# A change to a kernel

A Trainium2 kernel in Tile. Each change is traced through the code before it is run; then its result is given, and at the end why.

## The inputs

The reference program's inputs, by name, type and shape:

~~~text
x: float32 [4, 256, 48, 48]
L0_conv_w_qkv: float32 [1536, 256]
L0_conv_w_out: float32 [256, 512]
L0_conv_b_out: float32 [256]
L1_conv_w_h1: float32 [256, 1, 11, 3]
L1_conv_w_v1: float32 [256, 1, 3, 11]
L1_conv_w_h2: float32 [256, 1, 11, 3]
L1_conv_w_v2: float32 [256, 1, 3, 11]
L1_conv_bn_gamma: float32 [256]
L1_conv_bn_beta: float32 [256]
L1_conv_bn_mean: float32 [256]
L1_conv_bn_var: float32 [256]
L2_conv_theta_w: float32 [64, 256]
L2_conv_theta_b: float32 [64]
L2_conv_phi_w: float32 [64, 256]
L2_conv_phi_b: float32 [64]
L2_conv_g_w: float32 [64, 256]
L2_conv_g_b: float32 [64]
L2_conv_W_w: float32 [256, 64]
L2_conv_W_b: float32 [256]
L2_conv_bn_gamma: float32 [256]
L2_conv_bn_beta: float32 [256]
L3_conv_attn_w1: float32 [64, 256]
L3_conv_attn_w2: float32 [256, 64]
L3_conv_refine_w: float32 [256, 1, 3, 3]
L3_conv_refine_b: float32 [256]
~~~

## The kernel

This version passes the check below. Parts that the changes do not touch are left out, as marked.

~~~python
from contextlib import ExitStack
from itertools import chain
import concourse.bass as bass
import concourse.tile as tile
from concourse import mybir
from concourse.masks import make_identity
from concourse._compat import with_exitstack
F32 = mybir.dt.float32
AF = mybir.ActivationFunctionType
ALU = mybir.AluOpType
AX = mybir.AxisListType
P = 128
HW = 48
N = HW * HW
NK = 2
HEADS = 8
D = 64
NPAIR = HEADS // 2
JB = N // P
SL = 384
NSL = N // SL
# ... lines 22 to 25 left out
GN_EPS = 1e-5
BN_EPS = 1e-5
IN_EPS = 1e-5
SLOPE = 0.01
AS = 16
GRID = 13
PAD = 6
V_BOUT, V_G1, V_B1, V_M1, V_V1, V_WB, V_G2, V_B2, V_RB = range(9)
def _taps():
    at = set()
# ... lines 36 to 44 left out
    for _ in gen:
# ... lines 46 to 50 left out
L2C = NSL // 2
HALF = N // 2
LW = 2 * SL // P
SHIFT = {
# ... lines 55 to 61 left out
):
    nc = tc.nc
    B = x.shape[0]
    ctx = ExitStack()
    cpool = ctx.enter_context(tc.tile_pool(name="const", bufs=1))
    xpool = ctx.enter_context(tc.tile_pool(name="x", bufs=1))
    small = ctx.enter_context(tc.tile_pool(name="small", bufs=2))
# ... lines 69 to 72 left out
    def sc_tile():
        return ps_sc.tile([P, 2, 512], F32, tag="sc", name="sc")
    def pj_tile():
        return ps_pj.tile([P, 512], F32, tag="pj", name="pj")
    xv = x.rearrange("b (k p) n -> p k b n", p=P)
    ov = out.rearrange("b (k p) n -> p k b n", p=P)
    NX = B - 1
# ... lines 80 to 83 left out
    def load_x(b):
        parts = 3 if b == 0 else 1
        for i in range(parts):
            cols = slice(i * N // parts, (i + 1) * N // parts)
            for k in range(NK):
                eng = nc.scalar if b == 0 and k else nc.sync
# ... lines 90 to 93 left out
    vec = cpool.tile([P, 9, NK], F32, name="vec")
# ... lines 95 to 109 left out
    w2 = cpool.tile([D, NK * P], F32, name="w2")
# ... lines 111 to 119 left out
    mwy = cpool.tile([P, B, NK, 2], F32, name="mwy")
# ... lines 121 to 144 left out
    bst = cpool.tile([P, NK, B * NSL, 6], F32, name="bst")
    def rsqrt(o, i):
        nc.gpsimd.tensor_tensor(o, i, mhalf[:, : i.shape[1]], ALU.pow)
    GN_TICKS = NSL + 4
    of_k, clock = {}, {"t": -1}
    def gn(b, res, halves=range(NK), slices=range(NSL), first=False, placed=False):
# ... lines 151 to 181 left out
        def inverse():
            ps = columns()
            nc.tensor.matmul(ps[:, 0:NK], lhsT=gmat, rhs=res["sq"], start=True, stop=True)
            gv = small.tile([P, NK], F32, tag="gn_gv", name="gn_gv")
            nc.vector.tensor_scalar(gv, ps[:, 0:NK], GN_EPS, None, ALU.add)
            res["rs_"] = small.tile([P, NK], F32, tag="gn_rs", name="gn_rs", bufs=6)
            rsqrt(res["rs_"], gv)
# ... lines 189 to 229 left out
    rpool = main.enter_context(tc.tile_pool(name="rinv", bufs=1))
    lp = main.enter_context(tc.tile_pool(name="l1", bufs=1))
    HALVES = (slice(0, D), slice(D, P))
    def scores(u, j):
        ps = sc_tile()
# ... lines 235 to 246 left out
    def value(u, j, h):
        v = u["of"]["v"]
# ... lines 249 to 281 left out
    def total(u):
        ab = [pj_tile()[:, :SL] for _ in range(2)]
        for h, c in enumerate(HALVES):
            for r, out in zip(HALVES, ab):
                nc.tensor.matmul(
                    out[c], lhsT=ones[r], rhs=u["acc"][r, h, :], start=True, stop=True
                )
        if "shift" in u["of"]:
            rows = [op.tile([P, SL + 1], F32, tag="o", name="row")[:, :SL] for _ in ab]
        else:
            row = hpool.tile([P, 2, SL], F32, tag="half", name="row")
            rows = [row[:, i, :] for i in range(2)]
        for i in range(2):
            nc.scalar.copy(rows[i], ab[i])
        u["l6"] = small.tile([P, 2, LW], F32, tag="l6", name="l6")
        for c in HALVES:
            for i in range(2):
                nc.sync.dma_start(
                    u["l6"][c, i, :],
                    rows[i][c.start : c.start + 1, :].rearrange("o (p w) -> o p w", w=LW),
                )
# ... lines 303 to 320 left out
    def take(u):
        u["raw"] = rpool.tile([P, 2, SL], F32, tag="raw", name="raw")
        nc.scalar.copy(u["raw"], u["av"][:, :, :SL])
    def fold(u, eng):
        u["sum"] = u["o"]()
        eng.tensor_add(u["sum"], u["raw"][:, 0, :], u["raw"][:, 1, :])
    def divide(u, eng):
        o = u["sum"]
        eng.tensor_mul(o, o, u["rinv"])
        if "shift" in u["of"]:
            eng.tensor_scalar(o, o, u["of"]["shift"], None, ALU.add)
    def total_here(u):
        ps = pj_tile()
        for h, c in enumerate(HALVES):
# ... lines 335 to 337 left out
        u["l"] = ps
    def note(u):
        two = small.tile([P, 2], F32, tag="two", name="two")
        nc.vector.tensor_reduce(two[:, 0:1], u["l"][:, :SL], AX.X, ALU.add)
# ... lines 342 to 348 stand in the diff
        for _, fn in taps_due[:n]:
            fn()
        del taps_due[:n]
    FREE = 10**6
    EVICTED = (1, 2, 3, 4)
    AT_TOTAL, AT_FOLD, AT_INVERT, AT_DIVIDE, AT_AFTER = 3, 2, 5, 9, 11
    def last(u, t):
        take(u)
# ... lines 357 to 364 stand in the diff
                (fills, AT_TOTAL, lambda: total(u)), (due, AT_FOLD, lambda: fold(u, nc.gpsimd)),
                (due, AT_INVERT, lambda: invert(u)),
                (due, AT_DIVIDE, lambda: divide(u, nc.gpsimd)),
            ]
            after = AT_AFTER
        todo += [(fills, after, fn) for fn in u["after"]]
        for when, dt, fn in todo:
            when.setdefault(t + dt, []).append(fn)
    def attend(phases):
        groups = []
        for units, work, others in phases:
            for slot, fns in work.items():
                fills.setdefault(len(groups) + slot, []).extend(fns)
            st = {"others": [[gen, n, a, z, 0, 0] for gen, n, a, z in others], "at": 0}
            groups += [(u, g, st) for u in units for g in range(NG)]
        prev = None
        def lanes(some, st, t, ends):
            for lane in some:
                gen, n, a, z, done, ready = lane
                until = -(-n * (st["at"] + 1 - a) // (z - a))
                clock["final"] = final = st["at"] == z - 1
                while final or (done < until and t >= ready and not ends):
                    wait = next(gen, None)
                    if wait is None:
# ... lines 389 to 391 left out
        def do(table, t, which=lambda rank: True):
            jobs = [job if isinstance(job, tuple) else (5, job) for job in table.pop(t, ())]
            table[t] = [job for job in jobs if not which(job[0])]
            for rank, fn in sorted((job for job in jobs if which(job[0])), key=lambda job: job[0]):
                fn()
                if rank in EVICTED:
                    take_taps(1)
        for t, (u, g, st) in enumerate(groups):
            for j in range(g * G, (g + 1) * G):
                scores(u, j)
            do(fills, t, lambda rank: rank < 1)
            if prev is not None:
                add_up(*prev)
            do(due, t)
            ends = prev is not None and prev[1] == NG - 1
# ... lines 407 to 410 left out
            do(fills, t)
# ... lines 412 to 414 left out
            if prev is not None:
# ... lines 416 to 426 left out
        last(pu, len(groups))
        for t in sorted(set(due) | set(fills)):
            do(fills, t)
            do(due, t)
    wqv = wqkv.rearrange("(k p) (t c) -> p k t c", p=P, t=3)
    def project(b, norm, pair):
# ... lines 433 to 435 left out
        at = {}
# ... lines 437 to 445 left out
        def norms():
            w = at["w"]
            ps = pj_tile()
# ... lines 449 to 455 left out
            for k in range(NK):
                nc.scalar.activation(
                    w[:, k], w[:, k], AF.Identity, scale=norm["rs"][:, k : k + 1]
# ... lines 459 to 471 left out
        def qk(s, t):
            cols = slice(s * SL, (s + 1) * SL)
            to = pair["qk"[t]][:, cols]
# ... lines 475 to 521 left out
        def scale():
            n2 = small.tile([P, 2], F32, tag="n2", name="n2")
            nc.vector.tensor_reduce(n2, at["ss"], AX.X, ALU.add)
            nc.vector.tensor_scalar(n2, n2, 1e-24, None, ALU.max)
            rn = small.tile([P, 2], F32, tag="rn", name="rn")
            rsqrt(rn, n2)
            at["rn"] = rn
# ... lines 529 to 576 left out
            "scale": 1.0, "of": pair, "o": o_tile,
# ... lines 578 to 630 left out
    TURNS, ROUND, ROUND_TURNS = (2, 2, 3, 5, 6, 8), -1, (2, 4, 6, 8)
    def paced(gen):
        at, count, wait, turns = -9, 0, 0, TURNS
        while True:
            t, slot = clock["t"], clock["slot"]
            count = count if t == at else 0
# ... lines 637 to 639 left out
            if not clock["final"] and (t < at + wait or count >= most):
# ... lines 641 to 643 left out
            if wait is None:
                return
            at, count = t, count + 1
# ... lines 647 to 704 left out
    def strips(b, k, norm, res):
# ... lines 706 to 724 left out
        for n, taps in enumerate(ROUNDS):
# ... lines 726 to 729 left out
            to = bufs[(n + 1) % 3][:, :, 0]
            if last:
                res["acc"] = lp.tile([P, AS, AS], F32, tag="l1acc", name="l1acc")
                to = res["acc"].rearrange("p r c -> p (r c)")
# ... lines 734 to 739 left out
    def strips_pe(b, k, norm, res):
# ... lines 741 to 747 left out
        parts = wo.rearrange("p c n -> p (c n)").rearrange(
# ... lines 749 to 806 left out
    def gated(b, k, norm, res):
        acc = res["acc"]
        gate = lp.tile([P, AS, AS], F32, tag="gate", name="gate")
# ... lines 810 to 813 left out
        nc.scalar.activation(gate, acc, AF.Exp, bias=nb1[:, k : k + 1], scale=-1.0)
        yield 1
        nc.vector.tensor_scalar(gate, gate, 1.0, None, ALU.add)
        nc.vector.reciprocal(gate, gate)
        nc.vector.tensor_scalar(acc, gate, norm["nb"][:, k : k + 1], None, ALU.mult)
        nc.vector.tensor_scalar(
            gate, gate, norm["rs"][:, k : k + 1], 1.0, ALU.mult, ALU.add
# ... lines 821 to 823 left out
        up = gate.unsqueeze(3).to_broadcast([P, AS, AS, 3])
# ... lines 825 to 831 left out
    def project2(b, norm, s2):
        at = {}
        def start():
# ... lines 835 to 838 left out
            ps = pj_tile()
# ... lines 840 to 853 left out
            w = wqp.tile([P, NK, 3, P], F32, tag="w", name="w2")
            w = w.rearrange("p k t o -> p k (t o)")[:, :, : 3 * D]
            w = w.rearrange("p k (t d) -> p k t d", d=D)
            for k in range(NK):
                nc.scalar.activation(
                    w[:, k], w2c[:, k], AF.Identity, scale=norm["rs"][:, k : k + 1]
# ... lines 860 to 870 left out
        def both(s):
            ps = pj_tile()[:, :SL]
# ... lines 873 to 883 left out
            c = s % L2C
            nc.scalar.activation(
                s2["q"][HALVES[s // L2C], c * SL : (c + 1) * SL], ps[theta], AF.Identity,
                bias=at["bias"][theta, 0:1],
            )
        def g(s):
            ps = pj_tile()
# ... lines 891 to 898 left out
            nc.scalar.copy(
# ... lines 900 to 903 left out
                fetch(s + 2)
        return start, [[(1, lambda s=s: both(s)), (2, lambda s=s: g(s))] for s in range(NSL)]
    Y = {}
    def y_of(b):
# ... lines 908 to 915 stand in the diff
                nc.tensor.matmul(
                    out[cc], lhsT=Ww[r, c0 : c0 + D],
                    rhs=y_of(b)[r, c * SL : (c + 1) * SL], start=True, stop=True,
                )
        return [(c, ab[0]), (c + L2C, ab[1])]
# ... lines 921 to 931 stand in the diff
    def tap_matrices():
        xs = xsp.tile([P, NK, SL + 1], F32, tag="xs", name="taps3")
        xs = xs.rearrange("p k s -> p (k s)")[:, : NK * 3 * 4 * 32]
        made["taps3"] = taps3 = xs.rearrange("p (k d j o) -> p k d j o", k=NK, d=3, j=4)
        nc.gpsimd.memset(xs, 0.0)
        yield 1
        for (j, q), dc in SHIFT.items():
            r = slice(32 * q, 32 * q + 32)
            for k in range(NK):
                w = rfw[r, j, k, :].rearrange("p (d c) -> p d c", c=3)[:, :, dc : dc + 1]
                nc.gpsimd.tensor_tensor(
                    taps3[r, k, :, j, :],
                    ident[r, 32 * q : 32 * q + 32].unsqueeze(1).to_broadcast([32, 3, 32]),
                    w.to_broadcast([32, 3, 32]), ALU.mult,
                )
            yield 1
    def sample_means(b):
        for k in range(NK):
            nc.vector.bn_aggr(
                mwy[:, b, k, :],
                bst[:, k, b * NSL : (b + 1) * NSL, :].rearrange("p s f -> p (s f)"),
            )
    norms0 = [{} for _ in range(B)]
    norms1 = [{} for _ in range(B)]
    norms2 = [{"mv": mx[:, b]} for b in range(B)]
    pairs = [[{"p": p} for p in range(NPAIR)] for _ in range(B)]
    twos = [{} for _ in range(B)]
    def l1_all(b):
# ... lines 960 to 963 left out
        for _ in range(NSL - 1):
# ... lines 965 to 967 left out
        for _ in range(6):
# ... lines 969 to 973 left out
        for k in range(NK):
# ... lines 975 to 983 left out
            if k == 0:
                for s in range(NSL):
                    nc.vector.bn_stats(norm2["st"][:, k, s, :], X[b][:, k, s * SL : (s + 1) * SL])
# ... lines 987 to 989 left out
    def l1_last(b, ahead):
        norm, norm2 = norms1[b], norms2[b]
        res = [{} for _ in range(NK)]
# ... lines 993 to 996 left out
        def stats(k):
            for s in range(NSL):
                nc.vector.bn_stats(norm2["st"][:, k, s, :], X[b][:, k, s * SL : (s + 1) * SL])
# ... lines 1000 to 1021 left out
    l1 = [paced(l1_all(b)) for b in range(NX)]
    ahead = gn(B - 1, norms1[B - 1])
    lanes = l1_last(B - 1, ahead)
    def part(gen, n, last):
        while n > 0 or last:
            wait = next(gen, None)
            if wait is None:
# ... lines 1029 to 1034 left out
    def follow(start, slices, norm):
# ... lines 1036 to 1040 left out
        for c in range(L2C):
            while clock["t"] in taken:
                yield 1
            for _, fn in slices[c] + slices[c + L2C]:
                fn()
            yield 1
    def spread(work, fns, slots):
        for i, fn in enumerate(fns):
            work.setdefault(slots[i * len(slots) // len(fns)], []).append(fn)
# ... lines 1050 to 1052 left out
    def receive(s):
        cols = slice(s * SL, (s + 1) * SL)
        nc.sync.dma_start(X[NX][:, :, cols], xv[:, :, NX, cols])
# ... lines 1056 to 1062 left out
    for i, (b, p) in enumerate(order):
        work, others = {}, []
        if i + 1 < len(order):
            new = projs[i + 1]
            work[0] = [new["start"]]
            for s in range(NCH):
                work[NG * s + AT_CHUNK] = new["chunk"](s)
            for slot, fn in zip((n - 5, n - 3, n - 2, n - 1), new["scale"]):
                work[slot] = [fn]
            if i + 2 < len(order):
                work[n // 2] = [projs[i + 2]["prefetch"]]
                work[NG * (NCH - 1) + AT_CHUNK].append(projs[i + 2]["norms"])
        else:
            start, slices = project2(0, norms2[0], twos[0])
            work[1] = [start]
            for s in range(NSL):
                work[NG * s + AT_CHUNK] = slices[s]
        if (b, p) == (2, 0):
            for s in range(NSL):
                work.setdefault(s, []).append(lambda s=s: send(s))
                work.setdefault(s + NG, []).append(lambda s=s: receive(s))
        if (b, p) == (0, 0):
            for c in range(1, NX):
                work.setdefault(10 * c, []).append(lambda c=c: load_x(c))
            others.append((tap_weights(), WEIGHT_TICKS, 2, n - 2))
        if b > 0:
            end = n - 2 if p == NPAIR - 1 else n + 1
            others.append((l1[b - 1], FREE, 2 if p == 0 else 0, end))
        if (b, p) == (B - 1, NPAIR - 1):
            others.append((part(ahead, L1_AHEAD, False), L1_AHEAD, n - L1_AHEAD - 3, n))
        if p == 1 and b + 1 < B:
            others.append((gn(b + 1, norms0[b + 1], placed=True), NSL + 1, 0, n - 3 * NG))
        phases.append(([l0_unit(b, p, c, pairs[b][p]) for c in range(NCH)], work, others))
    n = L2C * NG
    for b in range(B):
        work, others = {}, []
        def stats(b, c):
            return [lambda k=k: w_stats(b, k, c) for k in range(NK)]
        if b > 0:
            spread(work, stats(b - 1, 1), [4, 5])
            spread(work, stats(b - 1, 2), [13, 14])
        if b + 1 < B:
            spread(work, stats(b, 0), [22, 23])
            start, slices = project2(b + 1, norms2[b + 1], twos[b + 1])
            if b + 2 < B:
                work[AT_TOTAL] = [(6, start)]
                for c in range(L2C):
                    work[NG * c + AT_PLACE] = slices[c] + slices[c + L2C]
            for gen in lanes:
                others.append((pace(gen), 1000, 4 if b == 0 else 0, n + 1))
            at = [s for s in range(n) if s in work or s % NG == AT_TOTAL]
            taken.update(b * n + len(order) * NCH * NG + s for s in at)
            if b + 2 == B:
                others.append((follow(start, slices, norms2[b + 1]), 1000, 0, n))
# ... lines 1117 to 1122 stand in the diff
    _drain(gn(0, norms0[0], first=True))
    projs[0]["norms"]()
    projs[0]["start"]()
    projs[1]["prefetch"]()
# ... lines 1127 to 1129 left out
        projs[0]["squares"](s)
    for fn in projs[0]["scale"]:
        fn()
    for s in range(NCH):
# ... lines 1134 to 1143 stand in the diff
    strict.enter_context(
        tc.manual_schedule(
            engines={
                mybir.EngineType.PE, mybir.EngineType.DVE, mybir.EngineType.Activation,
# ... lines 1148 to 1153 left out
    lp = l3.enter_context(tc.tile_pool(name="l3", bufs=1))
# ... lines 1155 to 1159 left out
    def cv_tile():
        return ps_cv.tile([P, 2, 512], F32, tag="cv", name="cv")
# ... lines 1162 to 1169 left out
    CH = (HB + 2) * W2
    CL = CH - 2
    pads = [lp.tile([P, W2 * W2], F32, tag=f"pad{i}", name=f"pad{i}") for i in range(4)]
    shifted = [lp.tile([P, 4, CH], F32, tag=f"sh{i}", name=f"sh{i}") for i in range(3)]
# ... lines 1174 to 1178 left out
    def w_product(i, c, ps):
        n, k = TILES[i]
        for j, cc in enumerate(HALVES):
            for h, r in enumerate(HALVES):
                c0 = k * P + j * D
                nc.tensor.matmul(
                    ps[cc, h, :SL], lhsT=Ww[r, c0 : c0 + D],
# ... lines 1186 to 1206 stand in the diff
    means = lp.tile([P, B, NK], F32, name="means")
    for k in range(NK):
        nc.vector.scalar_tensor_tensor(
            means[:, :, k], mwy[:, :, k, 0], sc2[:, k : k + 1], mx[:, :, k, 0], ALU.mult, ALU.add
        )
    all_b = bi2.unsqueeze(1).to_broadcast([P, B, NK])
# ... lines 1213 to 1219 stand in the diff
    gm = lp.tile([P, B, NK], F32, name="gm")
    edge = lp.tile([P, B, NK], F32, name="edge")
    minus = lp.tile([P, B, NK], F32, name="minus")
    dev = lp.tile([P, B, NK], F32, name="dev")
    dev2 = lp.tile([P, B, NK], F32, name="dev2")
    def edges():
        nc.vector.tensor_copy(gm.rearrange("p b k -> p (b k)"), of_groups)
        nc.vector.tensor_sub(edge, gm, all_b)
    def centres():
# ... lines 1229 to 1239 stand in the diff
            )
    def border(i):
        n, k = TILES[i]
        v = rows_of(i)
# ... lines 1244 to 1251 left out
    def square(i, c):
        n, k = TILES[i]
        if n not in squares3:
            squares3[n] = small.tile([P, NK, L2C], F32, tag="ssq", name="ssq")
        junk = lp.tile([P, GW], mybir.dt.bfloat16, tag="junk", name="junk3")
        nc.scalar.activation(
            junk.rearrange("p (h r c) -> p h r c", h=2, c=HW), inside(i, c), AF.Square,
# ... lines 1259 to 1323 stand in the diff
                self.rsa = small.tile([P, NK], F32, tag="rsa", name="rsa")
                nc.vector.tensor_mul(self.rsa, of["rs"], ga)
# ... lines 1326 to 1333 stand in the diff
            self.i, (n, self.k) = i, TILES[i]
            self.b = SEQ[n]
            self.chain = chains[n]
            self.z = XT[self.b][:, self.k, :]
            self.ps = {}
        def products(self, s):
            g, h = s // 2, s // L2C
            if s % 2 == 0:
                self.ps[g] = cv_tile()
            now["ps"] = self.ps[g][:, s % 2, SL:]
            out = self.ps[g][:, s % 2, :SL].rearrange("p (r c) -> p r c", c=HW)
            sh = shifted[(2 * self.i + h) % 3].rearrange("p j (r c) -> p j r c", c=W2)
            r0 = (s % L2C) * RS
            for dr in range(3):
                for j in range(4):
                    held = slice(0, HELD[j])
                    nc.tensor.matmul(
                        out[32 * j : 32 * j + 32], lhsT=made["taps3"][held, self.k, dr, j, :],
                        rhs=sh[held, j, r0 + dr : r0 + dr + RS, 0:HW],
# ... lines 1353 to 1363 left out
        def centre(self):
            self.c = small.tile([P, 1], F32, tag="in_c", name="in_c", bufs=3)
            nc.vector.tensor_scalar(self.c, self.st[:, 0, 0:1], -1.0 / GW, None, ALU.mult)
# ... lines 1367 to 1372 left out
        def moments(self):
            self.mv = mv = small.tile([P, 2], F32, tag="in_mv", name="in_mv")
            nc.vector.tensor_reduce(mv, self.st, AX.X, ALU.add)
            nc.vector.tensor_scalar(mv, mv, 1.0 / N, None, ALU.mult)
# ... lines 1377 to 1379 left out
            nc.vector.scalar_tensor_tensor(ve, d, -1.0, d, ALU.mult, ALU.mult)
            nc.vector.tensor_add(mv[:, 1:2], mv[:, 1:2], ve)
        def stats(self, s):
            if s == 0:
                self.bn = small.tile([P, NSL, 6], F32, tag="in_bn", name="in_bn")
            nc.vector.bn_stats(self.bn[:, s, :], self.ps[s // 2][:, s % 2, :SL])
        def aggregate(self):
            self.mv = small.tile([P, 2], F32, tag="in_mv", name="in_mv")
            nc.vector.bn_aggr(self.mv, self.bn.rearrange("p s f -> p (s f)"))
        def scales(self):
            k, ch = self.k, self.chain
            ve = small.tile([P, 1], F32, tag="in_ve2", name="in_ve2")
            nc.vector.tensor_scalar(
                ve, self.mv[:, 1:2], ch.rsa2[:, k : k + 1], IN_EPS, ALU.mult, ALU.add
            )
            self.ri = small.tile([P, 1], F32, tag="in_ri", name="in_ri")
            rsqrt(self.ri, ve)
            my = small.tile([P, 1], F32, tag="in_my", name="in_my")
            rb = vec[:, V_RB, k : k + 1]
            nc.vector.scalar_tensor_tensor(
                my, self.mv[:, 0:1], ch.rsa[:, k : k + 1], rb, ALU.mult, ALU.add
# ... lines 1401 to 1403 left out
        def shift(self):
            k = self.k
            self.sc = small.tile([P, 1], F32, tag="in_sc", name="in_sc")
            nc.vector.tensor_mul(self.sc, self.chain.rsa[:, k : k + 1], self.ri)
            self.sf = small.tile([P, 1], F32, tag="in_sf", name="in_sf")
            nc.vector.tensor_mul(self.sf, self.off, self.ri)
        def scale(self, g, fr=None):
            z = self.cols(g)
            if fr is not None:
                z = z.rearrange("p (h s) -> p h s", h=2)
            nc.scalar.activation(
                z, z if fr is None else fr[:, :, :SL], AF.Identity, bias=self.sf, scale=self.sc
            )
        def leak(self, g):
            z = self.cols(g)
            nc.vector.scalar_tensor_tensor(z, z, SLOPE, z, ALU.mult, ALU.max)
        def gain(self, g):
            z = self.cols(g).rearrange("p (r c) -> p r c", c=HW)
            r0 = 1 + 2 * RS * g
            nc.vector.scalar_tensor_tensor(
                z, rows_of(self.i)[:, r0 : r0 + 2 * RS, 1 : 1 + HW],
                bi2[:, self.k : self.k + 1], z, ALU.add, ALU.add,
            )
        def store(self, g, eng=None):
            (eng or nc.sync).dma_start(
                ov[:, self.k, self.b, g * GW : (g + 1) * GW], self.cols(g)
            )
# ... lines 1431 to 1457 stand in the diff
    for c in range(L2C):
        grow(1, c, ahead[c])
        if c + 1 < L2C:
# ... lines 1461 to 1476 stand in the diff
            held[c] = w_product(i, c, w_tile())
        for c in range(L2C):
            at(t - 9 + c, PRODUCT, lambda c=c: product(c))
            at(t - 9 + c, GROW, lambda c=c: grow(i, c, held[c]))
            at(t - 8 + c, SQUARE, lambda c=c: square(i, c))
        at(t - 9, PLACE, lambda: border(i))
    def put_tile(t, cv, final):
        for s in range(NSL):
            at(t + s, CONV, lambda s=s: cv.products(s))
        if final:
            for s in range(NSL - 1):
                at(t + s + 1, MOMENTS, lambda s=s: cv.stats(s))
            return
        for g in range(NG3):
            at(t + 2 * g + 2, EVICT, lambda g=g: cv.evict(g))
            at(t + 2 * g + 3, SQUARE, lambda g=g: cv.square(g))
        at(t + 3, FRONT, cv.centre)
# ... lines 1494 to 1506 stand in the diff
        if i > 1:
            put_before(t, i)
        if i:
# ... lines 1510 to 1520 stand in the diff
        if t == T - 1:
            cv = convs[-1]
            cv.stats(NSL - 1)
            cv.aggregate()
            cv.scales()
            cv.shift()
            for g in range(NG3):
                cv.scale(g, cv.ps[g])
                cv.leak(g)
                cv.gain(g)
                cv.store(g)
    said = nc.values_load(sound[0:1, 0:1])
# ... lines 1533 to 1555 left out
):
    nc = tc.nc
    B = x.shape[0]
    cpool = ctx.enter_context(tc.tile_pool(name="g_const", bufs=1))
    xpool = ctx.enter_context(tc.tile_pool(name="g_x", bufs=1))
    small = ctx.enter_context(tc.tile_pool(name="g_small", bufs=2))
# ... lines 1562 to 1564 left out
    def sc_tile():
        return ps_sc.tile([P, 2, 512], F32, tag="sc", name="sc")
    def pj_tile():
        return ps_pj.tile([P, 512], F32, tag="pj", name="pj")
# ... lines 1569 to 1575 left out
    vec = cpool.tile([P, 9, NK], F32, name="vec")
    nc.scalar.dma_start(vec, vecs)
    dw = cpool.tile([P, 4, NK, 33], F32, name="dw")
    nc.scalar.dma_start(dw, dww)
    thphi = cpool.tile([P, NK, P], F32, name="thphi")
    nc.scalar.dma_start(thphi, thphi_w.rearrange("(k p) o -> p k o", p=P))
    thphib = cpool.tile([D, 2], F32, name="thphib")
    nc.scalar.dma_start(thphib, thphi_b)
    gw = cpool.tile([P, NK, D], F32, name="gw")
    nc.scalar.dma_start(gw, g_w.rearrange("(k p) o -> p k o", p=P))
    gb = cpool.tile([P, D], F32, name="gb")
    nc.scalar.dma_start(gb, g_b.to_broadcast([P, D]))
    Ww = cpool.tile([P, NK * P], F32, name="Ww")
    for r in (0, D):
        nc.scalar.dma_start(Ww[r : r + D, :], W_w)
    w1 = cpool.tile([P, NK, D], F32, name="w1")
    nc.scalar.dma_start(w1, attn_w1.rearrange("(k p) o -> p k o", p=P))
    w2 = cpool.tile([D, NK * P], F32, name="w2")
    nc.scalar.dma_start(w2, attn_w2)
    rfw = cpool.tile([P, NK, 9], F32, name="rfw")
    nc.scalar.dma_start(rfw, refine_w)
    ident = cpool.tile([P, P], F32, name="ident")
    make_identity(nc, ident)
    gmat = cpool.tile([P, P], F32, name="gmat")
    nc.gpsimd.memset(gmat, 0.125)
    nc.gpsimd.affine_select(
        out=gmat, in_=gmat, compare_op=ALU.is_ge, fill=0.0, base=0,
        pattern=[[-8, 16], [0, 8]], channel_multiplier=1,
    )
    nc.gpsimd.affine_select(
        out=gmat, in_=gmat, compare_op=ALU.is_ge, fill=0.0, base=7,
        pattern=[[8, 16], [0, 8]], channel_multiplier=-1,
    )
    mhalf = cpool.tile([P, NK], F32, name="mhalf")
    nc.gpsimd.memset(mhalf, -0.5)
    def rsqrt(o, i):
        nc.gpsimd.tensor_tensor(o, i, mhalf[:, : i.shape[1]], ALU.pow)
    GN_TICKS = 8
    def gn(b, res):
# ... lines 1615 to 1624 left out
        ps = pj_tile()
# ... lines 1626 to 1634 left out
        ps = pj_tile()
        nc.tensor.matmul(ps[:, 0:NK], lhsT=gmat, rhs=sq, start=True, stop=True)
        gv = small.tile([P, NK], F32, tag="gn_gv", name="gn_gv")
# ... lines 1638 to 1681 left out
    def attend(units, pools):
# ... lines 1683 to 1703 left out
        def divide(u):
            r = u["odd"] * D
            s = D - r
            rinv = rpool.tile([P, 2, SL], F32, tag="rinv", name="rinv")
            nc.vector.reciprocal(rinv[r : r + D], u["av"][s : s + D, :, :SL])
            nc.vector.tensor_mul(
                u["o"].rearrange("p (h s) -> p h s", h=2), u["av"][r : r + D, :, :SL],
                rinv[r : r + D],
            )
        _drain(units[0]["prep"](units[0])[0])
        scores(units[0], 0)
        for i, u in enumerate(units):
            after = units[i + 1] if i + 1 < len(units) else None
            fills = list(u["fill"]())
# ... lines 1718 to 1720 left out
            total = sum(n for _, n in fills)
# ... lines 1722 to 1734 left out
    with ExitStack() as l0:
# ... lines 1736 to 1816 left out
        def l0_unit(b, pair, norm, h, c):
            cols = slice(c * IC, (c + 1) * IC)
            u = {"odd": h, "v0": h * D, "pt": {}}
            def prep(u):
                first = h == 0 and c == 0
# ... lines 1822 to 1866 left out
        for i, u in enumerate(units):
            def fill(i=i):
                if i and units[i - 1]["at"][2] == 1:
                    b, pair, _, c = units[i - 1]["at"]
# ... lines 1871 to 1877 left out
        b, pair, _, c = units[-1]["at"]
        _drain(out_proj(b, pair, c))
    ypool = ctx.enter_context(tc.tile_pool(name="g_y", bufs=1))
    y = ypool.tile([P, (B + 1) // 2, N], F32, name="y")
    bst = ypool.tile([P, NK, B * NSL, 6], F32, name="bst")
    with ExitStack() as l12:
        lp = l12.enter_context(tc.tile_pool(name="g_l1", bufs=1))
# ... lines 1885 to 1914 left out
        def layer1(b, k, norm):
# ... lines 1916 to 1967 left out
            gate = lp.tile([P, AS, AS], F32, tag="gate", name="gate")
# ... lines 1969 to 2031 left out
        def w_mul(b, k, s):
            r = (b % 2) * D
            ps = pj_tile()
            nc.tensor.matmul(
                ps[:, :SL], lhsT=Ww[r : r + D, k * P : (k + 1) * P],
                rhs=y_of(b)[:, s * SL : (s + 1) * SL], start=True, stop=True,
            )
            return ps
        def w_stats(b):
            for k in range(NK):
                for s in range(NSL):
                    ps = w_mul(b, k, s)
                    nc.vector.bn_stats(bst[:, k, b * NSL + s, :], ps[:, :SL])
                    yield
# ... lines 2046 to 2082 left out
        _drain(w_stats(B - 1))
    with ExitStack() as l3:
        lp = l3.enter_context(tc.tile_pool(name="g_l3", bufs=1))
        wk = l3.enter_context(tc.tile_pool(name="g_l3w", bufs=2))
        mv2 = lp.tile([P, NK, 2], F32, name="mv2")
        for k in range(NK):
            nc.vector.bn_aggr(mv2[:, k, :], bst[:, k].rearrange("p s f -> p (s f)"))
        sc2 = lp.tile([P, NK], F32, name="sc2")
        var2 = lp.tile([P, NK], F32, name="var2")
# ... lines 2092 to 2094 left out
        bi2 = lp.tile([P, NK], F32, name="bi2")
# ... lines 2096 to 2114 left out
        def before_conv(b):
# ... lines 2116 to 2136 left out
            hl = small.tile([D, 2], F32, tag="hl", name="hl")
# ... lines 2138 to 2206 left out
def kernel_body(tc, *args):
    sound = usual_path(tc, *args)
# ... lines 2209 to 2269 left out
~~~

## The check

Each version is built for the chip and then run in the instruction-level simulator with its race detector on. The run must end, and the outputs must be finite and agree with the reference within bounds. A version can fail by a data race, a semaphore race, a deadlock, NaN or inf, wrong values, a read of memory that it has not written, or a refusal by the build. The simulator fills memory that was never written with NaN and refuses most reads of bytes that still belong to an earlier tile. Tile gives a tile its slot at its first write; tiles of one tag take their slots in the order in which the code first writes them, while other ready work may be reordered; a deadlock over slots is found when the kernel is built.

## Change 1, to the kernel above

~~~diff
--- before.py
+++ after.py
@@ -342,7 +342,7 @@
         nc.vector.tensor_reduce(two[:, 1:2], u["l"][:, :SL], AX.X, ALU.min)
         nc.vector.tensor_add(lsum[:, 0:1], lsum[:, 0:1], two[:, 0:1])
         nc.vector.tensor_tensor(lmin[:, 0:1], lmin[:, 0:1], two[:, 1:2], ALU.min)
-    due, fills = {}, {}
+    due, fills, noted = {}, {}, []
     taps_due = []
     QUOTA = (1, 1, 0, 2, 2, 1, 2, 1, 2)
     def take_taps(n):
@@ -357,8 +357,12 @@
         if u.get("soon"):
             todo = [
                 (fills, 1, lambda: total_here(u)), (due, 2, lambda: fold(u, nc.vector)),
-                (due, 2, lambda: divide(u, nc.vector)), (due, 2, lambda: note(u)),
+                (due, 2, lambda: divide(u, nc.vector)),
             ]
+            if u.get("final"):
+                noted.append(lambda: note(u))
+            else:
+                todo.append((due, 2, lambda: note(u)))
             after = 3
         else:
             todo = [
@@ -908,8 +912,12 @@
         if b // 2 not in Y:
             Y[b // 2] = bigv.tile([P, 2, HALF], F32, tag="v", name="y")
         return Y[b // 2][:, b % 2, :]
-    def w_mul(b, k, c):
-        ab = [pj_tile()[:, :SL] for _ in range(2)]
+    def w_mul(b, k, c, wide=False):
+        if wide:
+            both = sc_tile()
+            ab = [both[:, i, :SL] for i in range(2)]
+        else:
+            ab = [pj_tile()[:, :SL] for _ in range(2)]
         for i, cc in enumerate(HALVES):
             for r, out in zip(HALVES, ab):
                 c0 = k * P + i * D
@@ -921,11 +929,19 @@
     def w_stats(b, k, c):
         for s, ps in w_mul(b, k, c):
             nc.vector.bn_stats(bst[:, k, b * NSL + s, :], ps)
+    mv3 = cpool.tile([P, NK, 2], F32, name="mv3")
+    var3 = cpool.tile([P, NK], F32, name="var3")
+    def earlier(k):
+        n = (B - 1) * NSL
+        nc.vector.bn_aggr(mv3[:, k, :], bst[:, k, :n].rearrange("p s f -> p (s f)"))
+        nc.vector.tensor_scalar(
+            var3[:, k : k + 1], mv3[:, k, 1:2], (B - 1) / B, BN_EPS, ALU.mult, ALU.add
+        )
     def l2_unit(b, c, s2):
         return {
             "pt": {}, "qc": slice(c * SL, (c + 1) * SL), "of": s2, "after": [],
             "paired": PAIRED if b == B - 1 else range(NG), "scale": D ** -0.5,
-            "soon": b == B - 1,
+            "soon": b == B - 1, "final": b == B - 1 and c == L2C - 1,
             "o": lambda: y_of(b)[:, c * SL : (c + 1) * SL],
         }
     made = {}
@@ -1117,6 +1133,8 @@
         else:
             spread(work, stats(b, 0), [16, 17])
             spread(work, stats(b, 1), [23, 24])
+            spread(work, [lambda n=n: sample_means(n) for n in range(NX)], [7, 10, 15])
+            spread(work, [lambda k=k: earlier(k) for k in range(NK)], [18, 21])
             others.append((tap_matrices(), 1 + len(SHIFT), 4, 22))
         phases.append(([l2_unit(b, c, twos[b]) for c in range(L2C)], work, others))
     projs[0]["prefetch"]()
@@ -1134,10 +1152,30 @@
         projs[0]["values"](s)
     projs[1]["norms"]()
     attend(phases)
-    for b in range(NX):
-        sample_means(b)
+    last_y = [w_mul(B - 1, k, L2C - 1, wide=True) for k in range(NK)]
     for k in range(NK):
-        w_stats(B - 1, k, L2C - 1)
+        for s, ps in last_y[k]:
+            nc.vector.bn_stats(bst[:, k, (B - 1) * NSL + s, :], ps)
+    sample_means(B - 1)
+    sc2 = cpool.tile([P, NK], F32, name="sc2")
+    bi2 = cpool.tile([P, NK], F32, name="bi2")
+    step = cpool.tile([P, NK], F32, name="step")
+    var2 = cpool.tile([P, NK], F32, name="var2")
+    nc.vector.tensor_sub(step, mwy[:, B - 1, :, 0], mv3[:, :, 0])
+    nc.vector.tensor_mul(var2, step, step)
+    nc.vector.scalar_tensor_tensor(
+        var3, mwy[:, B - 1, :, 1], 1.0 / B, var3, ALU.mult, ALU.add
+    )
+    nc.vector.scalar_tensor_tensor(
+        var2, var2, (B - 1) / B / B, var3, ALU.mult, ALU.add
+    )
+    rsqrt(sc2, var2)
+    nc.vector.scalar_tensor_tensor(
+        bi2, step, 1.0 / B, mv3[:, :, 0], ALU.mult, ALU.add
+    )
+    nc.vector.tensor_add(bi2, bi2, vec[:, V_WB, :])
+    nc.vector.tensor_sub(bi2, vec[:, V_WB, :], bi2)
+    noted[0]()
     strict.close()
     main.close()
     strict = ExitStack()
@@ -1186,21 +1224,9 @@
                     rhs=y_of(SEQ[n])[r, c * SL : (c + 1) * SL], start=True, stop=True,
                 )
         return ps
-    for sh in shifted:
-        nc.gpsimd.memset(sh[0:32, 2:4, :], 0.0)
+    nc.gpsimd.memset(shifted[0][0:32, 2:4, :], 0.0)
     first = [w_product(0, c, cv_tile()) for c in range(L2C)]
     ahead = [w_product(1, 0, w_tile())]
-    mv2 = lp.tile([P, NK, 2], F32, name="mv2")
-    for k in range(NK):
-        nc.vector.bn_aggr(mv2[:, k, :], bst[:, k].rearrange("p s f -> p (s f)"))
-    sc2 = lp.tile([P, NK], F32, name="sc2")
-    var2 = lp.tile([P, NK], F32, name="var2")
-    nc.vector.tensor_scalar(var2, mv2[:, :, 1], BN_EPS, None, ALU.add)
-    rsqrt(sc2, var2)
-    bi2 = lp.tile([P, NK], F32, name="bi2")
-    nc.vector.tensor_add(bi2, mv2[:, :, 0], vec[:, V_WB, :])
-    nc.vector.tensor_sub(bi2, vec[:, V_WB, :], bi2)
-    sample_means(B - 1)
     nc.vector.tensor_mul(sc2, sc2, vec[:, V_G2, :])
     nc.vector.tensor_mul(bi2, bi2, sc2)
     nc.vector.tensor_add(bi2, bi2, vec[:, V_B2, :])
@@ -1213,7 +1239,7 @@
     nc.vector.tensor_add(means, means, all_b)
     def columns_of(ps, n):
         return ps[:, 0, SL : SL + n]
-    of_groups = columns_of(first[0], B * NK)
+    of_groups = columns_of(first[L2C - 1], B * NK)
     nc.tensor.matmul(
         of_groups, lhsT=gmat, rhs=means.rearrange("p b k -> p (b k)"), start=True, stop=True
     )
@@ -1229,11 +1255,11 @@
         nc.vector.tensor_sub(minus, all_b, means)
         nc.vector.tensor_sub(dev, means, gm)
         nc.vector.tensor_mul(dev2, dev, dev)
-    def grow(i, c, ps):
+    def grow(i, c, ps, halves=range(2)):
         n, k = TILES[i]
         xs = XT[SEQ[n]][:, k, :].rearrange("p (h r c) -> p h r c", h=2, c=HW)
         to = inside(i, c)
-        for h in range(2):
+        for h in halves:
             nc.vector.scalar_tensor_tensor(
                 to[:, h], ps[:, h, :SL].rearrange("p (r c) -> p r c", c=HW),
                 sc2[:, k : k + 1], xs[:, h, c * RS : (c + 1) * RS, :], ALU.mult, ALU.add,
@@ -1259,65 +1285,82 @@
             bias=minus[:, SEQ[n], k : k + 1], accum_out=squares3[n][:, k, c : c + 1],
         )
     HELD = [96, 96, P, P]
-    def place(i, h, j, q, eng):
+    def place(i, h, j, q, how):
         to = shifted[(2 * i + h) % 3][32 * q : 32 * q + 32, j, :CL]
         c0 = h * HB * W2 + SHIFT[j, q]
         fr = pads[i % 4][32 * j : 32 * j + 32, c0 : c0 + CL]
-        if eng is nc.gpsimd:
-            eng.tensor_copy(to, fr)
+        if how == "sp":
+            nc.sync.dma_start(to, fr)
+        elif how == "act":
+            nc.scalar.copy(to, fr)
+        elif how == "pool":
+            nc.gpsimd.tensor_copy(to, fr)
         else:
-            eng.dma_start(to, fr)
-    def spread_out(i, h, own=None):
-        for j, q in SHIFT:
-            if q != j:
-                place(i, h, j, q, nc.sync)
+            nc.vector.tensor_copy(to, fr)
+    AWAY = [(0, 1), (2, 3), (0, 2), (2, 1), (1, 0), (3, 2), (1, 2), (3, 1)]
+    def spread_out(i, h):
+        for j, q in AWAY:
+            place(i, h, j, q, "sp")
         for j in range(4):
-            place(i, h, j, j, own or (nc.sync if h else nc.gpsimd))
+            place(i, h, j, j, ("sp", "act")[j % 2] if h else "pool")
+    def spread_first(h):
+        if h == 0:
+            how = dict(zip(AWAY, ("sp", "sp", "sp", "sp", "sp", "sp", "dve", "pool")))
+            how |= {(0, 0): "act", (1, 1): "act", (2, 2): "act", (3, 3): "pool"}
+        else:
+            how = dict.fromkeys(AWAY, "sp")
+            how |= {(0, 0): "act", (1, 1): "pool", (2, 2): "act", (3, 3): "pool"}
+        for (j, q), e in how.items():
+            place(0, h, j, q, e)
     class Chain:
         def __init__(self, n):
             self.n, self.b = n, SEQ[n]
         def steps(self):
             of, b = {}, self.b
-            def total(_):
+            def read(p):
+                of["raw"] = small.tile([P, NK], F32, tag="chain", name="chain")
+                n = 1 if p < P else NK
+                nc.scalar.copy(of["raw"][0:p, 0:n], of["ps"])
+                return of["raw"][0:p, 0:n]
+            def total():
                 of["sq"] = sq = small.tile([P, NK], F32, tag="gn_sq", name="gn_sq")
                 nc.vector.tensor_reduce(sq, squares3[self.n], AX.X, ALU.add)
                 nc.vector.scalar_tensor_tensor(
                     sq, sq, 1.0 / N, dev2[:, b, :], ALU.mult, ALU.add
                 )
-            def groups(ps):
-                of["ps"] = ps[:, 0:NK]
+            def groups():
+                of["ps"] = now["ps"][:, 0:NK]
                 nc.tensor.matmul(of["ps"], lhsT=gmat, rhs=of["sq"], start=True, stop=True)
-            def inverse(_):
+            def inverse():
                 gv = small.tile([P, NK], F32, tag="gn_gv", name="gn_gv")
-                nc.vector.tensor_scalar(gv, of["ps"], GN_EPS, None, ALU.add)
+                nc.vector.tensor_scalar(gv, of["raw"], GN_EPS, None, ALU.add)
                 of["rs"] = small.tile([P, NK], F32, tag="gn_rs", name="gn_rs", bufs=6)
                 rsqrt(of["rs"], gv)
-            def pooled(_):
+            def pooled():
                 of["pm"] = pm = small.tile([P, NK], F32, tag="pm", name="pm")
                 nc.vector.tensor_mul(pm, dev[:, b, :], of["rs"])
-            def first_layer(ps):
-                of["ps"] = ps[0:D, 0:1]
+            def first_layer():
+                of["ps"] = now["ps"][0:D, 0:1]
                 for k in range(NK):
                     nc.tensor.matmul(
                         of["ps"], lhsT=w1[:, k, :], rhs=of["pm"][:, k : k + 1],
                         start=k == 0, stop=k == NK - 1,
                     )
-            def hidden(_):
-                raw = small.tile([D, 1], F32, tag="hraw", name="hraw")
-                nc.vector.tensor_copy(raw, of["ps"])
+            def hidden():
+                raw = of["raw"][0:D, 0:1]
                 of["hl"] = hl = small.tile([D, 1], F32, tag="hl", name="hl")
                 nc.vector.scalar_tensor_tensor(hl, raw, SLOPE, raw, ALU.mult, ALU.max)
-            def second_layer(ps):
-                of["ps"] = ps[:, 0:NK]
+            def second_layer():
+                of["ps"] = now["ps"][:, 0:NK]
                 for k in range(NK):
                     nc.tensor.matmul(
-                        ps[:, k : k + 1], lhsT=w2[:, k * P : (k + 1) * P], rhs=of["hl"],
+                        of["ps"][:, k : k + 1], lhsT=w2[:, k * P : (k + 1) * P], rhs=of["hl"],
                         start=True, stop=True,
                     )
-            def gate(_):
+            def gate():
                 of["ga"] = small.tile([P, NK], F32, tag="ga", name="ga")
                 nc.scalar.activation(of["ga"], of["ps"], AF.Exp, scale=-1.0)
-            def scaled(_):
+            def scaled():
                 ga = of["ga"]
                 nc.vector.tensor_scalar(ga, ga, 1.0, None, ALU.add)
                 nc.vector.reciprocal(ga, ga)
@@ -1326,8 +1369,11 @@
                 self.rsa2 = small.tile([P, NK], F32, tag="rsa2", name="rsa2")
                 nc.vector.tensor_mul(self.rsa2, self.rsa, self.rsa)
             return [
-                (total, groups), (inverse, None), (pooled, first_layer), (hidden, second_layer),
-                (gate, scaled),
+                (0, FRONT, total), (0, SMALL, groups),
+                (1, FRONT, lambda: read(P)), (1, END, inverse),
+                (2, END, pooled), (2, AFTER, first_layer),
+                (3, AFTER, lambda: read(D)), (4, FRONT, hidden), (4, SMALL, second_layer),
+                (5, FRONT, gate), (5, END, scaled),
             ]
     class Conv:
         def __init__(self, i):
@@ -1431,27 +1477,35 @@
     sound = lp.tile([1, 1], mybir.dt.int32, name="sound")
     def judge():
         of = {}
-        def lows(_):
+        def lows():
             ok = lp.tile([P, 2, LW], F32, name="ok")
             nc.vector.tensor_scalar(ok[:, 0, :], lsum, SUM_HI, None, ALU.is_le)
             nc.vector.tensor_scalar(ok[:, 1, :], lmin, SUM_LO, None, ALU.is_ge)
             of["okm"] = lp.tile([P, 1], F32, name="okm")
             nc.vector.tensor_reduce(of["okm"], ok, AX.XY, ALU.min)
-        def count(ps):
-            of["ps"] = ps[0:1, 0:1]
+        def count():
+            of["ps"] = now["ps"][0:1, 0:1]
             nc.tensor.matmul(of["ps"], lhsT=of["okm"], rhs=ones[:, 0:1], start=True, stop=True)
-        def compare(_):
-            nc.vector.tensor_scalar(sound, of["ps"], P - 0.5, None, ALU.is_ge)
-        return [(lows, count), (compare, None)]
+        def read():
+            of["n"] = lp.tile([1, 1], F32, name="votes")
+            nc.scalar.copy(of["n"], of["ps"])
+        def compare():
+            nc.vector.tensor_scalar(sound, of["n"], P - 0.5, None, ALU.is_ge)
+        return [(0, FRONT, lows), (1, SMALL, count), (2, FRONT, read), (2, END, compare)]
     chains = [Chain(n) for n in range(B)]
     convs = [Conv(i) for i in range(len(TILES))]
-    grow(0, 0, first[0])
+    for c in range(L2C - 1):
+        grow(0, c, first[c], [0])
     edges()
     border(0)
+    grow(0, L2C - 1, first[L2C - 1], [0])
+    grow(0, 0, first[0], [1])
+    spread_first(0)
+    for sh in shifted[1:]:
+        nc.gpsimd.memset(sh[0:32, 2:4, :], 0.0)
     for c in range(1, L2C):
-        grow(0, c, first[c])
-    for h in range(2):
-        spread_out(0, h, nc.scalar)
+        grow(0, c, first[c], [1])
+    spread_first(1)
     centres()
     for c in range(L2C):
         square(0, c)
@@ -1461,16 +1515,15 @@
             ahead.append(w_product(1, c + 1, cv_tile()))
         square(1, c)
     border(1)
-    FRONT, CONV, PRODUCT, GROW, EVICT, SMALL, MOMENTS, SQUARE, SCALE, LAST, PLACE, STORE = range(12)
+    FRONT, CONV, PRODUCT, GROW, EVICT, SMALL, MOMENTS, SQUARE = range(8)
+    SCALE, LAST, PLACE, STORE, END, AFTER = range(8, 14)
     events = {}
     def at(t, rank, fn):
         events.setdefault(t, []).append((rank, fn))
     now = {}
     def put_chain(t, parts):
-        for dt, (head, tail) in enumerate(parts):
-            at(t + dt, FRONT, lambda fn=head: fn(None))
-            if tail:
-                at(t + dt, SMALL, lambda fn=tail: fn(now["ps"]))
+        for dt, rank, fn in parts:
+            at(t + dt, rank, fn)
     def put_before(t, i):
         held = {}
         def product(c):
@@ -1494,13 +1547,16 @@
         at(t + 8, FRONT, cv.moments)
         at(t + 8, FRONT, cv.scales)
         at(t + 8, LAST, cv.shift)
+        soon = t + 2 * NSL == T
         for g in range(NG3):
-            at(t + 9 + g, SCALE, lambda g=g: cv.scale(g))
-            at(t + 10 + g, LAST, lambda g=g: cv.leak(g))
-            at(t + 10 + g, LAST, lambda g=g: cv.gain(g))
-            at(t + 11 + g, STORE, lambda g=g: cv.store(g))
+            at(t + 9 + (0 if soon else g), SCALE, lambda g=g: cv.scale(g))
+            dt = 10 + (min(g, 1) if soon else g)
+            at(t + dt, LAST, lambda g=g: cv.leak(g))
+            at(t + dt, LAST, lambda g=g: cv.gain(g))
+            at(t + dt + 1 - soon, STORE, lambda g=g: cv.store(g))
     def reload(k):
         nc.sync.dma_start(XT[0][:, k, :], x_out[:, k, :])
+    T = len(convs) * NSL
     for i, cv in enumerate(convs):
         t = i * NSL
         put_tile(t, cv, i == len(convs) - 1)
@@ -1510,11 +1566,10 @@
             for h in range(2):
                 at(max(0, t - 6 + 3 * h), PLACE, lambda i=i, h=h: spread_out(i, h))
         if i % NK == 0:
-            put_chain(t + 1, chains[i // NK].steps())
+            put_chain(t + 2, chains[i // NK].steps())
         if i < NK:
             at(t + 14, STORE, lambda k=cv.k: reload(k))
     put_chain(8, judge())
-    T = len(convs) * NSL
     for t in range(max(T, max(events) + 1)):
         for _, fn in sorted(events.get(t, ()), key=lambda job: job[0]):
             fn()
~~~

### Trace

1. Hunks in order:
   - `noted` list; the last unit's `note` is deferred.
   - `w_mul(..., wide)` writes an `sc` tile (two banks) instead of two `pj` tiles.
   - New `mv3`, `var3` and `earlier(k)`, reading `bst[:, k, :n]`; a "final" key on units.
   - `sample_means(n)` and `earlier(k)` move into slots 7, 10, 15 and 18, 21 of the last phase.
   - After `attend`: the wide products, a merged variance, `sc2`, `bi2`, `step`, `var2` in `cpool`.
   - Layer-3 start: one memset first, `mv2` removed, `of_groups` moves to `first[L2C - 1]`.
   - `grow(halves)`, `place(how)`, `AWAY`, `spread_first`.
   - Chain and judge become (dt, rank, fn), with ACT reads into tag `chain` and tile `votes`.
   - The order of the first grows and placements changes; ranks END=12 and AFTER=13; the last-but-one tile's tail is shortened; chains start at `t + 2`.

2. Deferred note. `noted.append(lambda: note(u))` binds `last`'s parameter. "final" needs `b == B - 1 and c == L2C - 1`, so one entry exists, and `l0_unit` units are handled by `u.get`. `note` reads `u["l"]`, a `pj` tile. Could that tile be overtaken while held? After the last `total_here` the printed code takes no further `pj` tile: the closing products use `wide=True`. `noted[0]()` runs before `strict.close()`, and the tile lives until its read.

3. Wide product. `both[:, i, :SL]` is 384 fp32, 1536 bytes, in bank i of the tile. For each `cc`, row half 0 writes `ab[0]` and row half 1 writes `ab[1]`. The Trainium skill says two row tiles must not write one bank at once; here they have separate banks. Both `last_y` tiles are written before either is read. The `sc` buffer count is left out. Even a reused slot would wait only for DVE `bn_stats` of k=0, which needs only the k=0 matmuls, so no dependency cycle arises from those data. Columns of `y_of(B - 1)` for c=2 come from the last unit's `divide`, emitted in the closing loop of `attend`, before the products.

4. Does `earlier` or `sample_means` read unwritten `bst`? N=2304, SL=384, NSL=6, L2C=3. In the last phase `stats(b - 1, 1)` sits at 4, 5 and `stats(b - 1, 2)` at 13, 14. `earlier` runs at 18 and 21 over `(B - 1) * NSL` slices, all written by 14. `spread` gives slot `slots[i * 3 // NX]`. B comes from a shape; the `(2, 0)` unit requires B of at least 3, and the three-slot list fits NX=3. With B=4 the slots are 7, 10, 15, so sample 2 falls after 14. Samples 0 and 1 finished in earlier phases. With B=3 sample 1 would sit at 10, before 14, but no printed line says B=3. This stays a small residue.

5. Arithmetic. Each sample has equal count. Pooled mean is mean3 + step/B; code: `step * 1.0 / B + mv3[:, :, 0]`. Pooled variance is (B-1)/B·var3 + var_last/B + (B-1)/B²·step². Code: `var3` holds the first term plus BN_EPS, then `mwy[..., 1] / B` is added, then `var2 * (B - 1) / B / B`. It matches, with epsilon counted once. `bi2` then goes through the same two lines as before. `mwy[:, B - 1]` is written by `sample_means(B - 1)` just above, after the `bn_stats` calls. All shapes are [P, NK].

6. Lifetimes. `sc2` and `bi2` are now in `cpool`, which outlives `main.close()`. The additions are a few [P, 2] or [P, 2, 2] tiles, tens of bytes of data each; the full total cannot be formed.

7. `of_groups` in `first[2]`, bank 0, columns 384 to 384+B·NK−1 (391 for B=4). Does `start=True` damage the products? The skill says first_mm clears bits, not data, and these products are complete. `edges()` copies `gm` out before `grow(0, 2, ..., [0])` reads the same bank; `first[2]` is kept for the later `[1]` half. No slot is lost.

8. First placement. `spread_first(0)` reads pad columns 0 to `SHIFT + CL`. With HB=24, W2=50, CL=26·50−2=1298, that is pad rows 0 to 25. Row 25 is the first row of half 1, chunk 0. Is it written? `grow(0, 0, first[0], [1])` stands just before. Half 0 has chunks 0, 1, then 2. `border(0)` already ran ahead of most grows in the old order, right after `edges()`. `spread_first(1)` follows the remaining `[1]` chunks. Writes are complete for both reads.

9. Coverage of `shifted`. AWAY plus the diagonals gives q in {0,1,2} for j=0 and 1, and {1,2,3} for j=2 and 3. `HELD` reads 96 partitions for j=0, 1 and all 128 for j=2, 3; the q=0 strip there is the memset `[0:32, 2:4]`. `shifted[0]` is zeroed before, and `shifted[1:]` before `spread_first(1)`. The largest rhs column is CH−3, below CL. All bytes have writers.

10. Engine legality. ACT and SP copies are plain. DVE copies (1, 2), partitions 32–63 to 64–95; the general path's `reciprocal` on DVE likewise reads and writes different halves. Pool copies (3, 1), 96–127 to 32–63. The skill says each core owns its partitions for ordinary compute, but states no rule on a shifted output start. All operands are SBUF, 32 partitions, with quadrant starts. Pool's preceding memset is not what it reads, as `pads` comes from `grow` on DVE. This is the least certain operand.

11. Chain timing, i=0, start 2. Tick 2: `total`, `groups` into `ps[1]` bank 0, after `products(2)` by rank. Tick 3 FRONT: ACT `read(P)`, END `inverse`. Tick 4: `pooled`, then `first_layer` at AFTER into `ps[2]` bank 0. Tick 5 AFTER: `read(D)`. Tick 6: `hidden`, `second_layer` into the next tile's `ps[0]`. Tick 7: `gate`, `scaled`. `cv.scales` is at tick 8 FRONT, so `rsa2` exists. Evicts of `ps[1]` and `ps[2]` are at 4 and 6. `read(P)` fills [128, 2] before `inverse`; `read(D)` fills [64, 1] before `hidden`. Middle, i=2: tile 3's squares end at tick 12 and the total is at 14. Last, for eight tiles, i=6: ticks 38 to 43, `scales` at 44.

12. Judge: `count` at tick 9 SMALL, `read` at 10 FRONT, `compare` at 10 END. No chain uses `now` at 9. `ps[1]` of tile 1 is evicted at tick 10, rank 4, after the read.

13. Tail: `soon` holds for t=36, T=48, with T assigned before the loop. Shift at 44, scales at 45, leak and gain at 46, 47, 47, store in the same tick by rank 11 after 9. Evicts ended at 42. The final block at T−1 comes after. Ranks are bound before `steps()` and `judge()` are called.

14. Weighing: no certain fault follows. The riskiest new access is `spread_first(0)` reading pad row 25, closed by `grow(0, 0, first[0], [1])`. Residues are the Pool copy across quadrants, the hidden B and the unseen space total. The forecast is a pass.

Verdict before the run: it passes the check (chance of passing: 79 in 100).

### Result

The version passed the check. It also gave the right result on a Trainium2 chip.

## Why change 1 passed

A near version read memory that it had not written, or went out of bounds:

~~~text
RuntimeError: Attempt to read data for sbuf tensor pad0_32732 (id: 3625) accessed memory that's potentially conflicting with
  - qv_29746 (line 840, 
~~~

From that version to this one:

~~~diff
--- before.py
+++ after.py
@@ -1500,8 +1500,9 @@
     border(0)
     grow(0, L2C - 1, first[L2C - 1], [0])
+    grow(0, 0, first[0], [1])
     spread_first(0)
     for sh in shifted[1:]:
         nc.gpsimd.memset(sh[0:32, 2:4, :], 0.0)
-    for c in range(L2C):
+    for c in range(1, L2C):
         grow(0, c, first[c], [1])
     spread_first(1)
~~~

The place that could break most easily is the first placement. `spread_first(0)` reads `pads[0]` through `fr = pads[i % 4][32 * j : 32 * j + 32, c0 : c0 + CL]`. With `CL = CH - 2`, and on the reading HB=24 and W2=50 (their definitions are left out), a half-0 read covers pad rows 0 to 25. Row 25 is the first image row of the lower half, which `grow` writes only for h=1, chunk 0. The change splits the grows by half, so the `[0]` grows and `border(0)` alone leave that row's image columns unwritten.

The line `grow(0, 0, first[0], [1])`, placed before `spread_first(0)`, writes it.

The near version lacks that line there and runs all three `[1]` grows after `spread_first(0)`. Its message names a read of `pad0` whose bytes conflict with an earlier `qv` tile: the bytes had not yet been taken over by a write to the pad. The printed part of the message does not name the reading instruction. The two versions differ only in when that grow runs, and the only reads of `pads[0]` that it moves past are the copies and DMAs of `spread_first(0)`. The rule comes from the check: most reads of bytes still belonging to an earlier tile are refused.

The trace in hindsight. The forecast was right. Step 8 decided it: it found that half 0 reads row 25 and named the line that writes it. Step 9's count of the largest rhs column stands: row 16 + 2 + 7 = 25 and column 47 give 25·50 + 47 = 1297, as its "CH−3, below CL" says with CH=1300.

Step 6 and step 3 rested on left-out totals and the `sc` buffer count; step 8 took HB and W2 from lines not printed, and step 4 left B open, its order being safe for B=4 but not for B=3. The passing build and run settle the space total, the slot count, the sample order for the tested B and, with the correct chip result, the Pool copy across quadrants in step 10 for that run. Two details are wrong or too strong, and neither changes the forecast. Step 6 gives "tens of bytes" for each new `cpool` tile, but a [P, 2] or [P, 2, 2] fp32 tile holds 8 or 16 bytes of data per partition. Step 10 says that `pads` comes from `grow` on DVE, but `border(0)` also works on the pad, and its body and engine are left out.

To carry over. When a tile's writes are split into halves and a reader is moved between them, compute the reader's last row, overlap rows included, and check that the write of that row precedes it.
